# A change to a kernel

A Trainium2 kernel in Tile for eight cores. Each change is traced through the code before it is run; then its result is given, and at the end why.

## The inputs

From the reference program:

~~~python
kernel_name = 'mk_sandwich_d1_jaxref_r8_b0f2b5'
~~~

The reference program's inputs, by name, type and shape, before any split over the cores:

~~~text
L0_attn_x: bfloat16 [8, 256, 256]
L0_attn_Wq: bfloat16 [256, 256]
L0_attn_Wk: bfloat16 [256, 64]
L0_attn_Wv: bfloat16 [256, 64]
L0_attn_Wo: bfloat16 [256, 256]
L0_attn_b_out: bfloat16 [256]
L0_ffn_w_router: bfloat16 [8, 256]
L0_ffn_wg: bfloat16 [8, 640, 256]
L0_ffn_wu: bfloat16 [8, 640, 256]
L0_ffn_wd: bfloat16 [8, 256, 640]
L0_ffn_sg: bfloat16 [2, 640, 256]
L0_ffn_su: bfloat16 [2, 640, 256]
L0_ffn_sd: bfloat16 [2, 256, 640]
~~~

## The kernel

This version passes the check below.

~~~python
import numpy as np
import concourse.bass as bass
from concourse import mybir
F32 = mybir.dt.float32
BF = mybir.dt.bfloat16
H16 = mybir.dt.float16
ACT = mybir.ActivationFunctionType
ALU = mybir.AluOpType
AX = mybir.AxisListType
T, D, NH, NG, HD = 256, 256, 32, 8, 8
E, I = 8, 640
PMAX = 60000.0
HOLD = 15
FALLBACK = True
SCALE = 1.0 / np.sqrt(8.0)
NEG = -1.0e30
def input_shard_spec():
    return {"L0_attn_x": (("core_a", "core_b", "hbm"), None, None)}
def _consts():
    h = np.zeros((128, 1664), np.float32)
    h[:, 0:128] = np.eye(128)
    inv = 1.0 / 10000.0 ** (np.arange(0, HD, 2, dtype=np.float32) / HD)
    fr = np.outer(np.arange(T, dtype=np.float32), inv)
    p = np.arange(128)
    h[:, 128:128 + T] = np.cos(fr).T[p % 4]
    h[:, 128 + T:128 + 2 * T] = np.sin(fr).T[p % 4] * np.where(p % 8 < 4, -1.0, 1.0)[:, None]
    for k in range(4):
        h[:, 640 + 128 * k:768 + 128 * k] = ((p % 32) // 8 == k)[:, None]
        h[:, 1152 + 128 * k:1280 + 128 * k] = (p // 32 == k)[:, None]
    sel = np.zeros((128, 4, 128), np.float32)
    for j in range(4):
        for g in range(4):
            for d in range(8):
                sel[32 * g + 8 * j + d, j, 32 * g + d] = 1.0
    f = np.zeros((128, 142), np.float32)
    f[:, 0:128] = np.eye(128)
    for k in range(4):
        f[:, 128 + k] = (p % 32) // 8 == k
    f[:, 132] = p % 32 != 8
    f[:, 133] = -1.0 * (p % 32 == 8)
    for k in range(4):
        f[:, 134 + k] = p // 32 == k
    for tb in range(2):
        f[:, 138 + tb] = 1.0 / ((p + 128 * tb) * 2.0 ** -7 + 2.0 ** -14)
    b = np.zeros((128, 256), np.float32)
    b[:, 0:128] = np.where(p[None, :] > p[:, None], NEG, 0.0)
    b[:, 128:] = np.eye(128)
    return h, sel.reshape(128, 512), f, b
def kernel(tc, ins, outs):
    nc = tc.nc
    x_d = ins["L0_attn_x"]
    h_np, sel_np, f_np, b_np = _consts()
    import ml_dtypes
    ch_d = nc.inline_tensor(h_np.astype(np.float16), name="ch16")
    cs_d = nc.inline_tensor(sel_np.astype(np.float16), name="csel")
    cf_d = nc.inline_tensor(f_np, name="cf32")
    cb_d = nc.inline_tensor(b_np.astype(ml_dtypes.bfloat16), name="cbf")
    SYNC = mybir.DependencyInfo(mybir.DependencyClass.Sync, mybir.DependencyReason.DATA)
    with tc.sbuf_pool(name="w", bufs=1) as wp, tc.sbuf_pool(name="wk", bufs=3) as wk, \
            tc.psum_pool(name="ps", bufs=3) as ps:
        BUFS = {"s2": 3, "ms": 1, "pv": 1}
        def P(shape, dt, tag):
            return ps.tile(shape, dt, tag=tag, name=tag, bufs=BUFS[tag])
        def S2():
            return P([128, 2, 512], F32, "s2")
        MANUAL = {mybir.EngineType.PE, mybir.EngineType.Activation, mybir.EngineType.DVE, mybir.EngineType.Pool}
        msched = tc.manual_schedule(engines=MANUAL)
        msched.__enter__()
        res = wp.tile([128, 2, D + 2], BF, name="res")
        wz = wp.tile([128, 512], H16, name="wz")
        nc.vector.memset(wz[:], 0.0)
        wbank = P([128, 512], F32, "pv")
        def warm(n):
            for _ in range(n):
                nc.tensor.matmul(wbank[:], lhsT=wz[:, 0:128], rhs=wz[:], start=True, stop=True, skip_group_check=True)
        x_sb = wp.tile([128, 2, D], BF, name="x_sb")
        wq = wp.tile([128, 2, 256], BF, name="wq")
        wkk = wp.tile([128, 2, 64], BF, name="wkk")
        wv = wp.tile([128, 2, 64], BF, name="wv")
        ch = wp.tile([128, 640], H16, name="ch")
        cm = wp.tile([128, 2, 4, 128], H16, name="cm")
        cf = wp.tile([128, f_np.shape[1]], F32, name="cf")
        cb = wp.tile([128, 256], BF, name="cb")
        cs = wp.tile([128, 4, 128], H16, name="cs")
        wo = wp.tile([128, 2, 256], BF, name="wo")
        bo = wp.tile([1, 256], BF, name="bo")
        wr = wp.tile([8, 256], BF, name="wr")
        nc.sync.dma_start(out=x_sb[:, 0, :], in_=x_d[0, 0:128])
        nc.scalar.dma_start(out=wkk[:], in_=ins["L0_attn_Wk"].rearrange("(k p) c -> p k c", p=128))
        nc.sync.dma_start(out=wq[:], in_=ins["L0_attn_Wq"].rearrange("(k p) c -> p k c", p=128))
        nc.scalar.dma_start(out=ch[:], in_=ch_d[:, 0:640])
        nc.sync.dma_start(out=x_sb[:, 1, :], in_=x_d[0, 128:256])
        nc.scalar.dma_start(out=cm[:].rearrange("p a j t -> p (a j t)"), in_=ch_d[:, 640:1664])
        nc.sync.dma_start(out=wv[:], in_=ins["L0_attn_Wv"].rearrange("(k p) c -> p k c", p=128))
        def late_loads():
            nc.gpsimd.dma_start(out=wo[:], in_=ins["L0_attn_Wo"].rearrange("(k p) c -> p k c", p=128))
            nc.gpsimd.dma_start(out=bo[:], in_=ins["L0_attn_b_out"].rearrange("(o c) -> o c", o=1))
            nc.gpsimd.dma_start(out=cf[:], in_=cf_d[:, :])
            nc.gpsimd.dma_start(out=cb[:], in_=cb_d[:, :])
            nc.gpsimd.dma_start(out=wr[:], in_=ins["L0_ffn_w_router"][:, :])
            nc.gpsimd.dma_start(out=cs[:].rearrange("p j m -> p (j m)"), in_=cs_d[:, :])
        identh = ch[:, 0:128]
        cosT = ch[:, 128:128 + T]
        sinT = ch[:, 128 + T:128 + 2 * T]
        ident32 = cf[:, 0:128]
        lo = cf[:, 138:140]
        maskb = cb[:, 0:128]
        identb = cb[:, 128:256]
        nc.scalar.preload_act_table(ACT.Exp)
        nhalf = wp.tile([128, 2], F32, name="nhalf")
        nc.gpsimd.memset(nhalf[:], -0.5)
        econ = wp.tile([128, 8], F32, name="econ")
        nc.gpsimd.memset(econ[:], float(np.exp(1.0)))
        va = wp.tile([128, 2, NG, 9], H16, name="va")
        nc.gpsimd.memset(va[:, :, :, 8:9], 1.0)
        ones = wp.tile([1, 128], BF, name="ones")
        nc.gpsimd.memset(ones[:], 1.0)
        onec = wp.tile([128, 1], BF, name="onec")
        nc.gpsimd.memset(res[:, 1, D:D + 2], 0.0)
        nc.gpsimd.memset(onec[:], 1.0)
        rank = wp.tile([128, 8], F32, name="rank")
        for e in range(8):
            nc.gpsimd.memset(rank[:, e:e + 1], float(8 - e))
        warm(8)
        tri = wp.tile([128, 512], H16, name="tri")
        nc.gpsimd.memset(tri[:], 1.0)
        nc.gpsimd.affine_select(out=tri[:], in_=tri[:], pattern=[[0, 4], [1, 128]], compare_op=ALU.is_ge,
                                fill=0.0, base=0, channel_multiplier=-1)
        def ln_stats(src, name, keep=None):
            pool = wk if keep is None else wp
            mv = pool.tile([128, 2], F32, name=f"{name}mv{keep}")
            ve = pool.tile([128, 1], F32, name=f"{name}ve{keep}")
            rs = wk.tile([128, 1], F32, name=name + "rs")
            st = wk.tile([128, 6], F32, name=name + "st")
            first = nc.vector.bn_stats(out=st[:], in_=src)
            nc.vector.bn_aggr(out=mv[:], in_=st[:])
            nc.vector.tensor_scalar_add(out=ve[:], in0=mv[:, 1:2], scalar1=1e-5)
            nc.gpsimd.tensor_tensor(out=rs[:], in0=ve[:], in1=nhalf[:, 0:1], op=ALU.pow)
            if keep is not None:
                xmv[keep], xve[keep] = mv, ve
            return mv, rs, first
        xmv, xve = {}, {}
        wqk = wp.tile([128, 2, 2, 2, 256], BF, name="wqk")
        xnT = wp.tile([128, 2, T], H16, name="xnT")
        v1 = wq[:].rearrange("p k (h d) -> p k h d", d=8)
        kv = wkk[:].rearrange("p k (g d) -> p k g d", d=8)
        v2 = wqk[:, :, 1, 0, :].rearrange("p k (h d) -> p k h d", d=8)
        def ln1_apply(b, mv, rs):
            xn = wk.tile([128, D], H16, name="xn")
            nc.vector.tensor_scalar(out=xn[:], in0=x_sb[:, b, :], scalar1=mv[:, 0:1], scalar2=rs[:],
                                    op0=ALU.subtract, op1=ALU.mult)
            return xn
        def ln1_transpose(b, xn):
            tp = P([128, 2, 128], H16, "ms")
            for k in range(2):
                nc.tensor.transpose(tp[:, k, :], xn[:, 128 * k:128 * k + 128], identh)
            nc.scalar.copy(out=xnT[:, :, 128 * b:128 * b + 128], in_=tp[:])
        mv0, rs0, gate = ln_stats(x_sb[:, 0, :], "l1", 0)
        for k in range(2):
            wka = wqk[:, k, 0, 1, :].rearrange("p (g j d) -> p g j d", g=8, j=4)
            wkr = wqk[:, k, 1, 1, :].rearrange("p (g j d) -> p g j d", g=8, j=4)
            nc.vector.tensor_copy(out=wka, in_=kv[:, k].unsqueeze(2).broadcast_to([128, 8, 4, 8]))
            nc.gpsimd.tensor_copy(out=wkr[:, :, :, 0:4], in_=kv[:, k, :, 4:8].unsqueeze(2).broadcast_to([128, 8, 4, 4]))
            nc.gpsimd.tensor_copy(out=wkr[:, :, :, 4:8], in_=kv[:, k, :, 0:4].unsqueeze(2).broadcast_to([128, 8, 4, 4]))
        nc.scalar.copy(out=v2[:, :, :, 0:4], in_=v1[:, :, :, 4:8])
        nc.scalar.copy(out=v2[:, :, :, 4:8], in_=v1[:, :, :, 0:4])
        xn0 = ln1_apply(0, mv0, rs0)
        ln1_transpose(0, xn0)
        warm(1)
        mv1, rs1, _ = ln_stats(x_sb[:, 1, :], "l1", 1)
        xn1 = ln1_apply(1, mv1, rs1)
        late_loads()
        def tload(shape, name, src):
            t_ = wp.tile(shape, BF, name=name)
            i_ = nc.sync.dma_start_transpose(out=t_[:], in_=src)
            tc.add_manual_dep(i_.ins, gate.ins.name, SYNC, reason="weights after the first loads")
            return t_
        ffw = []
        for nm, e2 in [("s", 0)] + [("w", e) for e in range(4)]:
            g = tload([128, 2, 2 * I], f"{nm}g{e2}", ins[f"L0_ffn_{nm}g"][2 * e2:2 * e2 + 2].rearrange("e i h -> (e i) h"))
            u = tload([128, 2, 2 * I], f"{nm}u{e2}", ins[f"L0_ffn_{nm}u"][2 * e2:2 * e2 + 2].rearrange("e i h -> (e i) h"))
            d = tload([128, 5, 2 * D], f"{nm}d{e2}", ins[f"L0_ffn_{nm}d"][2 * e2:2 * e2 + 2].rearrange("e h i -> (e h) i"))
            ffw += [(g, u, d, 0), (g, u, d, 1)]
        qk = wp.tile([128, 2, 2, T], H16, name="qk")
        qbd = wp.tile([128, 2, 4, T], H16, name="qbd")
        kg = wp.tile([128, 2, 4, T], H16, name="kg")
        def project_pe(b):
            tsl = slice(128 * b, 128 * b + 128)
            pr = [P([128, 4, 128], F32, "pv"), S2()[:, 0, :].rearrange("p (a t) -> p a t", a=4)]
            for ar in (1, 0):
                for q in range(2):
                    for c in range(2):
                        for k in range(2):
                            w_ = wq[:, k, 128 * c:128 * c + 128] if (ar, q) == (0, 0) else wqk[:, k, ar, q, 128 * c:128 * c + 128]
                            nc.tensor.matmul(pr[ar][:, 2 * q + c, :], lhsT=w_, rhs=xnT[:, k, tsl], start=(k == 0), stop=(k == 1))
            return pr
        def rotary(b, pr):
            tsl = slice(128 * b, 128 * b + 128)
            r16 = wk.tile([128, 4, 128], H16, name="r16")
            nc.scalar.copy(out=r16[:], in_=pr[1])
            t1 = wk.tile([128, 4, 128], H16, name="t1")
            nc.vector.tensor_tensor(out=t1[:], in0=pr[0][:],
                                    in1=cosT[:, tsl].unsqueeze(1).broadcast_to([128, 4, 128]), op=ALU.mult)
            t2 = wk.tile([128, 4, 128], H16, name="t2")
            nc.vector.tensor_tensor(out=t2[:], in0=r16[:], in1=sinT[:, tsl].unsqueeze(1).broadcast_to([128, 4, 128]), op=ALU.mult)
            nc.vector.tensor_tensor(out=qk[:, :, :, tsl].rearrange("p q c t -> p (q c) t"), in0=t1[:], in1=t2[:], op=ALU.add)
            for hf in range(2):
                nc.vector.tensor_tensor(out=kg[:, hf, :, tsl], in0=qk[:, 1, hf, tsl].unsqueeze(1).broadcast_to([128, 4, 128]),
                                        in1=cm[:, 1], op=ALU.mult)
                nc.vector.tensor_tensor(out=qbd[:, hf, :, tsl], in0=qk[:, 0, hf, tsl].unsqueeze(1).broadcast_to([128, 4, 128]),
                                        in1=cm[:, 0], op=ALU.mult)
        def project_v():
            v = P([128, 2, 64], F32, "ms")
            for b in range(2):
                for k in range(2):
                    nc.tensor.matmul(v[:, b, :], lhsT=xnT[:, k, 128 * b:128 * b + 128], rhs=wv[:, k, :], start=(k == 0), stop=(k == 1))
            nc.scalar.copy(out=va[:, :, :, 0:8], in_=v[:].rearrange("p b (g d) -> p b g d", d=8))
        pr0 = project_pe(0)
        rotary(0, pr0)
        ln1_transpose(1, xn1)
        pr1 = project_pe(1)
        rotary(1, pr1)
        ctxT = wp.tile([128, 2, T], H16, name="ctxT")
        x1 = wp.tile([128, 2, D], F32, name="x1")
        xfT = wp.tile([128, 2, T], F32, name="xfT")
        xbT = wp.tile([128, 2, T], BF, name="xbT")
        every = wp.tile([128, 2, 8, D + 2], BF, name="every")
        okt = wp.tile([128, 2, NH], BF, name="okt")
        comb = wp.tile([128, 2, 8], F32, name="comb")
        sca = wp.tile([128, 2, 8], F32, name="sca")
        wrT = wp.tile([128, 2, 8], F32, name="wrT")
        acc = wp.tile([128, 2, D], F32, name="acc")
        jobs = [[(0, u // 4, u % 4, 0), (0, (u + 1) // 4, (u + 1) % 4, 0)] for u in range(0, 8, 2)]
        jobs += [[(1, u // 4, u % 4, 0), (1, u // 4, u % 4, 1)] for u in range(8)]
        pts, pvt = {}, {}
        def S(i):
            st = S2()
            for z, (tb, hf, gg, sb) in enumerate(jobs[i]):
                nc.tensor.matmul(st[:, z, :], lhsT=kg[:, hf, gg, 128 * sb:128 * sb + 128],
                                 rhs=qbd[:, hf, :, 128 * tb:128 * tb + 128], start=True, stop=True, skip_group_check=True)
            pt = wk.tile([128, 2, 512], H16, name="pt", bufs=6)
            nc.scalar.activation(out=pt[:], in_=st[:], func=ACT.Exp, scale=float(SCALE))
            z0 = 0 if tb == 0 else 1
            sel = pt[:, z0:2, :].rearrange("p z (j t) -> p (z j) t", j=4)
            if i in (1, 2, 3):
                sel = pt[:, 1, :].rearrange("p (j t) -> p j t", j=4)
                nc.vector.tensor_tensor(out=pt[:, 0, :], in0=pt[:, 0, :], in1=tri[:], op=ALU.mult)
                z0 = 1
            nc.gpsimd.affine_select(out=sel, in_=sel, pattern=[[0, 4 * (2 - z0)], [1, 128]], compare_op=ALU.is_ge,
                                    fill=0.0, base=0, channel_multiplier=-1)
            pts[i] = pt
        def fill(n):
            idle = S2()
            for _ in range(n):
                nc.tensor.matmul(idle[:, 0, :], lhsT=wz[:, 0:128], rhs=wz[:], start=True, stop=True, skip_group_check=True)
        def V(i):
            pt = pts[i]
            for z, (tb, hf, gg, sb) in enumerate(jobs[i]):
                if sb != tb:
                    continue
                if tb not in pvt:
                    pvt[tb] = P([128, NH, 9], F32, "pv")
                for j in range(4):
                    for s2 in range(tb + 1):
                        nc.tensor.matmul(pvt[tb][:, 16 * hf + 4 * gg + j, :], lhsT=pt[:, s2 if tb else z, 128 * j:128 * j + 128],
                                         rhs=va[:, s2, 4 * hf + gg, :], start=(s2 == 0), stop=(s2 == tb))
        def check(tb, rc):
            hi = wk.tile([128, NH], F32, name="hi")
            nc.vector.tensor_scalar(out=hi[:], in0=rc[:], scalar1=1.0 / PMAX, scalar2=None, op0=ALU.is_ge)
            nc.vector.scalar_tensor_tensor(out=okt[:, tb, :], in0=rc[:], scalar=lo[:, tb:tb + 1], in1=hi[:],
                                           op0=ALU.is_le, op1=ALU.mult)
        def post(tb, pv):
            tsl = slice(128 * tb, 128 * tb + 128)
            rc = wk.tile([128, NH], F32, name="rc")
            nc.vector.reciprocal(out=rc[:], in_=pv[:, :, 8])
            ctx = wk.tile([128, NH, 8], H16, name="ctx")
            nc.vector.tensor_tensor(out=ctx[:], in0=pv[:, :, 0:8], in1=rc[:].unsqueeze(2).broadcast_to([128, NH, 8]), op=ALU.mult)
            yield
            cp = P([128, 2, 128], H16, "ms")
            for k in range(2):
                nc.tensor.transpose(cp[:, k, :], ctx[:].rearrange("p h d -> p (h d)")[:, 128 * k:128 * k + 128], identh)
            nc.vector.tensor_copy(out=ctxT[:, :, tsl], in_=cp[:])
            yield
            ao = P([128, D], F32, "ms")
            nc.tensor.matmul(ao[:], lhsT=ones[:], rhs=bo[:], start=True, stop=False)
            for k in range(2):
                nc.tensor.matmul(ao[:], lhsT=ctxT[:, k, tsl], rhs=wo[:, k, :], start=False, stop=(k == 1))
            mv, rs, _ = ln_stats(ao[:], "l2")
            xa = wk.tile([128, D], F32, name="xa")
            sxa = wk.tile([128, 1], F32, name="sxa")
            nc.vector.scalar_tensor_tensor(out=xa[:], in0=ao[:], scalar=2.0 / D, in1=x_sb[:, tb, :], op0=ALU.mult, op1=ALU.mult,
                                           accum_out=sxa[:])
            mm = wk.tile([128, 1], F32, name="mm")
            nc.vector.scalar_tensor_tensor(out=mm[:], in0=mv[:, 0:1], scalar=-2.0, in1=xmv[tb][:, 0:1], op0=ALU.mult, op1=ALU.mult)
            cov2 = wk.tile([128, 1], F32, name="cov2")
            nc.vector.tensor_tensor(out=cov2[:], in0=sxa[:], in1=mm[:], op=ALU.add)
            yield
            t3 = wk.tile([128, 1], F32, name="t3")
            nc.vector.scalar_tensor_tensor(out=t3[:], in0=mv[:, 1:2], scalar=rs[:], in1=cov2[:], op0=ALU.mult, op1=ALU.add)
            v3 = wk.tile([128, 1], F32, name="v3")
            nc.vector.scalar_tensor_tensor(out=v3[:], in0=t3[:], scalar=rs[:], in1=xve[tb][:], op0=ALU.mult, op1=ALU.add)
            rs3 = wk.tile([128, 1], F32, name="rs3")
            nc.gpsimd.tensor_tensor(out=rs3[:], in0=v3[:], in1=nhalf[:, 0:1], op=ALU.pow)
            an = wk.tile([128, D], F32, name="an")
            nc.vector.tensor_scalar(out=an[:], in0=ao[:], scalar1=mv[:, 0:1], scalar2=rs[:], op0=ALU.subtract, op1=ALU.mult)
            nc.vector.tensor_tensor(out=x1[:, tb, :], in0=an[:], in1=x_sb[:, tb, :], op=ALU.add)
            yield
            xnf = wk.tile([128, D], F32, name="xnf")
            nc.vector.tensor_scalar(out=xnf[:], in0=x1[:, tb, :], scalar1=xmv[tb][:, 0:1], scalar2=rs3[:],
                                    op0=ALU.subtract, op1=ALU.mult)
            yield
            xl = S2()[:, 0, :]
            xp = xl[:, 0:256].rearrange("p (k t) -> p k t", k=2)
            for k in range(2):
                nc.tensor.transpose(xp[:, k, :], xnf[:, 128 * k:128 * k + 128], ident32)
            nc.vector.tensor_copy(out=xbT[:, :, tsl], in_=xp)
            nc.vector.tensor_copy(out=xfT[:, :, tsl], in_=xp)
            yield
            lg = xl[:, 256:264]
            for k in range(2):
                nc.tensor.matmul(lg, lhsT=xfT[:, k, tsl], rhs=wrT[:, k, :], start=(k == 0), stop=(k == 1))
            nl = wk.tile([128, 8], F32, name="nl")
            nc.vector.tensor_scalar_mul(out=nl[:], in0=lg, scalar1=-1.0)
            nc.gpsimd.tensor_tensor(out=sca[:, tb, :], in0=econ[:], in1=nl[:], op=ALU.pow)
            yield
            check(tb, rc)
        def router():
            sc = wk.tile([128, 2, 8], F32, name="sc")
            nc.vector.tensor_scalar_add(out=sc[:], in0=sca[:], scalar1=1.0)
            nc.vector.reciprocal(out=sc[:], in_=sc[:])
            cur = sc
            sels = []
            for r in range(2):
                mx = wk.tile([128, 2], F32, name="mx")
                nc.vector.reduce_max(out=mx[:], in_=cur[:], axis=AX.X)
                eq = wk.tile([128, 2, 8], F32, name="eq")
                nc.vector.tensor_tensor(out=eq[:], in0=cur[:], in1=mx[:].unsqueeze(2).broadcast_to([128, 2, 8]), op=ALU.is_equal)
                yield
                nc.vector.tensor_tensor(out=eq[:], in0=eq[:], in1=rank[:].unsqueeze(1).broadcast_to([128, 2, 8]), op=ALU.mult)
                k1 = wk.tile([128, 2], F32, name="k1")
                nc.vector.reduce_max(out=k1[:], in_=eq[:], axis=AX.X)
                oh = wk.tile([128, 2, 8], F32, name="oh")
                nc.vector.tensor_tensor(out=oh[:], in0=eq[:], in1=k1[:].unsqueeze(2).broadcast_to([128, 2, 8]), op=ALU.is_equal)
                sels.append((mx, oh))
                yield
                if r == 0:
                    cur = wk.tile([128, 2, 8], F32, name="cur2")
                    nc.vector.scalar_tensor_tensor(out=cur[:], in0=oh[:], scalar=-4.0, in1=sc[:], op0=ALU.mult, op1=ALU.add)
            tot = wk.tile([128, 2], F32, name="tot")
            nc.vector.tensor_tensor(out=tot[:], in0=sels[0][0][:], in1=sels[1][0][:], op=ALU.add)
            nc.vector.reciprocal(out=tot[:], in_=tot[:])
            sel = wk.tile([128, 2, 8], F32, name="sel")
            nc.vector.tensor_tensor(out=sel[:], in0=sels[0][1][:], in1=sels[1][1][:], op=ALU.add)
            yield
            nc.vector.tensor_tensor(out=sel[:], in0=sel[:], in1=sc[:], op=ALU.mult)
            nc.vector.tensor_tensor(out=comb[:], in0=sel[:], in1=tot[:].unsqueeze(2).broadcast_to([128, 2, 8]), op=ALU.mult)
        def step(g, n=1):
            for _ in range(n):
                next(g, None)
        ORDER = [(0, 0), (1, 0), (2, 0), (0, 1), (1, 1), (2, 1), (3, 0), (4, 0), (3, 1), (4, 1)]
        def ffn(order):
            act = {}
            chunks = [(tb, 2 * p + q, c) for p, tb in order for q in range(2) for c in range(5)]
            pend = []
            seen = []
            tails = []
            def down(tb, n):
                if n == 0:
                    return
                ns = (0, 1) if n == 1 else (n,)
                y = P([128, D], F32, "ms" if n > 1 and n % 2 else "pv")
                seen.append(n)
                for m in ns:
                    _, _, dT, q = ffw[m]
                    for c in range(5):
                        nc.tensor.matmul(y[:], lhsT=act[tb, m, c], rhs=dT[:, c, D * q:D * q + D],
                                         start=(m == ns[0] and c == 0), stop=(m == n and c == 4))
                if n == 1:
                    nc.vector.tensor_copy(out=acc[:, tb, :], in_=y[:])
                else:
                    nc.vector.scalar_tensor_tensor(out=acc[:, tb, :], in0=y[:], scalar=comb[:, tb, n - 2:n - 1],
                                                   in1=acc[:, tb, :], op0=ALU.mult, op1=ALU.add)
                if n == 9:
                    tails.append(final[0](tb))
            def gate_up(grp, s_, gu, m):
                a_ = wk.tile([128, 512], BF, name="act", bufs=20)
                nc.vector.tensor_tensor(out=a_[:, 0:m], in0=s_[:, 0:m], in1=gu[:, 1, 0:m], op=ALU.mult)
                for z, key in enumerate(grp):
                    act[key] = a_[:, 128 * z:128 * z + 128]
            prev = None
            for i in range(0, len(chunks), 4):
                gu = S2()
                grp = chunks[i:i + 4]
                for z, (tb, n, c) in enumerate(grp):
                    gT, uT, _, q = ffw[n]
                    for a, w in ((0, gT), (1, uT)):
                        for k in range(2):
                            nc.tensor.matmul(gu[:, a, 128 * z:128 * z + 128], lhsT=w[:, k, I * q + 128 * c:I * q + 128 * c + 128],
                                             rhs=xbT[:, k, 128 * tb:128 * tb + 128], start=(k == 0), stop=(k == 1))
                m = 128 * len(grp)
                s_ = wk.tile([128, 512], BF, name="silu")
                nc.scalar.activation(out=s_[:, 0:m], in_=gu[:, 0, 0:m], func=ACT.Silu)
                if prev:
                    gate_up(*prev)
                for t_ in tails:
                    step(t_)
                if pend and (i >= 4 * HOLD or i >= 24 and pend[0][1] < 2):
                    for _ in range(2 if len(pend) > 2 else 1):
                        down(*pend.pop(0))
                if prev:
                    for tb, n, c in prev[0]:
                        if c == 4:
                            pend.append((tb, n))
                prev = (grp, s_, gu, m)
                yield
            gate_up(*prev)
            for tb, n, c in prev[0]:
                if c == 4:
                    pend.append((tb, n))
            for key in pend:
                down(*key)
            for t_ in tails:
                for _ in t_:
                    pass
        final = [None]
        def exchange(every, res, f):
            with tc.collective(replica_groups=[list(range(8))], shared_outs=[every[:]], sems=2) as cc:
                def fin(tb):
                    mv, rs, _ = ln_stats(acc[:, tb, :], "l4")
                    yield
                    fn = wk.tile([128, D], F32, name="fn")
                    nc.vector.tensor_scalar(out=fn[:], in0=acc[:, tb, :], scalar1=mv[:, 0:1], scalar2=rs[:],
                                            op0=ALU.subtract, op1=ALU.mult)
                    nc.vector.tensor_tensor(out=res[:, tb, 0:D], in0=fn[:], in1=x1[:, tb, :], op=ALU.add)
                    cc.remote_dma_broadcast_einops(every[:, tb], res[:, tb, :], remote_sem=cc.sems[tb], repeat="R p f -> S p R f")
                    cc.wait_inc(cc.sems[tb], 16, acquire=[every[:, tb]])
                    nc.sync.dma_start(out=outs[0].rearrange("r (b p) d -> b p r d", p=128)[tb], in_=every[:, tb, :, 0:D])
                final[0] = fin
                for _ in f:
                    pass
        S(0)
        S(1)
        project_v()
        S(2)
        S(3)
        wrp = P([128, 2, 8], BF, "ms")
        for k in range(2):
            nc.tensor.transpose(wrp[:, k, :], wr[:, 128 * k:128 * k + 128], identb[0:8, 0:8])
        nc.vector.tensor_copy(out=wrT[:], in_=wrp[:])
        S(4)
        V(0)
        S(5)
        V(1)
        S(6)
        V(2)
        S(7)
        V(3)
        p0 = post(0, pvt[0])
        step(p0)
        S(8)
        step(p0)
        V(4)
        step(p0)
        S(9)
        V(5)
        step(p0)
        S(10)
        V(6)
        S(11)
        V(7)
        fill(2)
        V(8)
        fill(2)
        V(9)
        step(p0, 2)
        V(10)
        V(11)
        p1 = post(1, pvt[1])
        f = ffn(ORDER)
        ro = router()
        for n0, n1, nr in [(0, 1, 0), (1, 1, 0), (0, 1, 0), (0, 1, 0), (0, 1, 0), (1, 1, 0), (0, 0, 0), (0, 1, 0), (0, 1, 0),
                           (0, 0, 1), (0, 0, 1), (0, 0, 1), (0, 0, 1), (0, 0, 1), (0, 0, 1)]:
            step(p1, n1)
            step(f)
            step(p0, n0)
            step(ro, nr)
        okf = wp.tile([128, 1], F32, name="okf")
        nc.vector.reduce_sum(out=okf[:], in_=okt[:].rearrange("p a b -> p (a b)"), axis=AX.X)
        nc.vector.tensor_scalar(out=res[:, 0, D:D + 2], in0=okf[:].broadcast_to([128, 2]), scalar1=float(2 * NH), scalar2=None,
                                op0=ALU.not_equal)
        exchange(every, res, f)
        anyb = wp.tile([128, 1], BF, name="anyb")
        nc.vector.reduce_max(out=anyb[:], in_=every[:, 0, :, D], axis=AX.X)
        okp = P([1, 1], F32, "ms")
        nc.tensor.matmul(okp[:], lhsT=anyb[:], rhs=onec[:], start=True, stop=True)
        bad = wp.tile([1, 1], mybir.dt.int32, name="bad")
        nc.vector.tensor_copy(out=bad[:], in_=okp[:])
        msched.__exit__(None, None, None)
        def safe_attention(tb, kaug, pv):
            tsl = slice(128 * tb, 128 * tb + 128)
            nj = 4 if tb == 0 else 2
            for hf in range(2):
                mt = wp.tile([128, 4, 128], BF, name=f"m{tb}{hf}")
                nc.gpsimd.memset(mt[:], 0.0)
                for gg in range(4):
                    rows = slice(32 * gg, 32 * gg + 32)
                    for j0 in range(0, 4, nj):
                        s_ = S2()[:, 0, :].rearrange("p (j s) -> p j s", j=nj)
                        nc.tensor.matmul(s_[:, :, 128 * tb:128 * tb + 128], lhsT=identb,
                                         rhs=maskb.unsqueeze(1).broadcast_to([128, nj, 128]),
                                         start=True, stop=True, skip_group_check=True)
                        for jj in range(nj):
                            nc.tensor.matmul(s_[:, jj, :], lhsT=qbd[rows, hf, j0 + jj, tsl], rhs=qk[rows, 1, hf, 0:512 // nj],
                                             start=False, stop=True, skip_group_check=True)
                        nc.vector.reduce_max(out=mt[:, j0:j0 + nj, 32 * gg + 8], in_=s_, axis=AX.X)
                rp = P([128, 4, 128], F32, "ms")
                for j in range(4):
                    nc.tensor.matmul(rp[:, j, :], lhsT=cs[:, j, :], rhs=qk[:, 0, hf, tsl], start=True, stop=False)
                    nc.tensor.matmul(rp[:, j, :], lhsT=mt[:, j, :], rhs=identb, start=False, stop=True)
                qa = wk.tile([128, 4, 128], H16, name="qa")
                nc.scalar.copy(out=qa[:], in_=rp[:])
                for gg in range(4):
                    rows = slice(32 * gg, 32 * gg + 32)
                    pts = []
                    for sb in range(tb + 1):
                        st = S2()
                        nc.tensor.matmul(st[:, 0, :], lhsT=kaug[rows, hf, 128 * sb:128 * sb + 128], rhs=qa[rows],
                                         start=True, stop=True)
                        pt = wk.tile([128, 4, 128], H16, name="spt", bufs=6)
                        nc.scalar.activation(out=pt[:], in_=st[:, 0, :].rearrange("p (j t) -> p j t", j=4), func=ACT.Exp, scale=float(SCALE))
                        if sb == tb:
                            nc.gpsimd.affine_select(out=pt[:], in_=pt[:], pattern=[[0, 4], [1, 128]], compare_op=ALU.is_ge,
                                                    fill=0.0, base=0, channel_multiplier=-1)
                        pts.append(pt)
                    for j in range(4):
                        h = 16 * hf + 4 * gg + j
                        for sb in range(tb + 1):
                            nc.tensor.matmul(pv[:, h, :], lhsT=pts[sb][:, j, :], rhs=va[:, sb, 4 * hf + gg, :],
                                             start=(sb == 0), stop=(sb == tb))
        if FALLBACK:
            unsafe = nc.values_load(bad[0:1, 0:1], min_val=0, max_val=128)
            with tc.If(unsafe > 0, preferred_fallthrough_block=False, name="unsafe"):
                kaug = wp.tile([128, 2, T], H16, name="kaug")
                nc.vector.tensor_scalar(out=kaug[:], in0=qk[:, 1], scalar1=cf[:, 132:133], scalar2=cf[:, 133:134],
                                        op0=ALU.mult, op1=ALU.add)
                for tb in range(2):
                    pv = P([128, NH, 9], F32, "pv")
                    safe_attention(tb, kaug, pv)
                    for _ in post(tb, pv):
                        pass
                res2 = wp.tile([128, 2, D + 2], BF, name="res2")
                nc.vector.memset(res2[:, :, D:D + 2], 0.0)
                every2 = wp.tile([128, 2, 8, D + 2], BF, name="every2")
                for _ in router():
                    pass
                exchange(every2, res2, ffn(ORDER))
~~~

## The check

Each version is built for the chip and then run in the instruction-level simulator with its race detector on. The run must end, and the outputs must be finite and agree with the reference within bounds. A version can fail by a data race, a semaphore race, a deadlock, NaN or inf, wrong values, a read of memory that it has not written, or a refusal by the build. The simulator fills memory that was never written with NaN and refuses most reads of bytes that still belong to an earlier tile. Tile gives a tile its slot at its first write; tiles of one tag take their slots in the order in which the code first writes them, while other ready work may be reordered; a deadlock over slots is found when the kernel is built. The race detector takes semaphore waits and drains, with what follows from them, as order. Queue order serves between TensorE's matmuls and transposes, except in the row-tile case below; on another engine it does not order a compute instruction's write after an earlier compute instruction's read, whatever the distance. It also counts as data races, when nothing orders them, two engines on one PSUM bank and 32-partition quadrant, reads included; two matmuls from different row tiles of one tiling mode into one bank and quadrant; and two Pool instructions in which different Q7 cores both read or both write the same 16 partitions, the cores being counted from each operand's start partition. A wait on an engine's compute instruction covers its earlier compute instructions. Most reads of SBUF or PSUM bytes last written under another tensor's name are refused, padding included.

## Change 1, to the kernel above

~~~diff
--- before.py
+++ after.py
@@ -109,6 +109,8 @@
         nc.scalar.preload_act_table(ACT.Exp)
         nhalf = wp.tile([128, 2], F32, name="nhalf")
         nc.gpsimd.memset(nhalf[:], -0.5)
+        eps = wp.tile([128, 1], F32, name="eps")
+        nc.gpsimd.memset(eps[:], 1e-5)
         econ = wp.tile([128, 8], F32, name="econ")
         nc.gpsimd.memset(econ[:], float(np.exp(1.0)))
         va = wp.tile([128, 2, NG, 9], H16, name="va")
@@ -187,28 +189,30 @@
         def project_pe(b):
             tsl = slice(128 * b, 128 * b + 128)
             pr = [P([128, 4, 128], F32, "pv"), S2()[:, 0, :].rearrange("p (a t) -> p a t", a=4)]
-            for ar in (1, 0):
-                for q in range(2):
-                    for c in range(2):
+            for c in range(2):
+                for ar in (1, 0):
+                    for q in range(2):
                         for k in range(2):
                             w_ = wq[:, k, 128 * c:128 * c + 128] if (ar, q) == (0, 0) else wqk[:, k, ar, q, 128 * c:128 * c + 128]
-                            nc.tensor.matmul(pr[ar][:, 2 * q + c, :], lhsT=w_, rhs=xnT[:, k, tsl], start=(k == 0), stop=(k == 1))
+                            nc.tensor.matmul(pr[ar][:, 2 * c + q, :], lhsT=w_, rhs=xnT[:, k, tsl], start=(k == 0), stop=(k == 1))
             return pr
-        def rotary(b, pr):
+        def rotary(b, pr, hf):
             tsl = slice(128 * b, 128 * b + 128)
-            r16 = wk.tile([128, 4, 128], H16, name="r16")
-            nc.scalar.copy(out=r16[:], in_=pr[1])
-            t1 = wk.tile([128, 4, 128], H16, name="t1")
-            nc.vector.tensor_tensor(out=t1[:], in0=pr[0][:],
-                                    in1=cosT[:, tsl].unsqueeze(1).broadcast_to([128, 4, 128]), op=ALU.mult)
-            t2 = wk.tile([128, 4, 128], H16, name="t2")
-            nc.vector.tensor_tensor(out=t2[:], in0=r16[:], in1=sinT[:, tsl].unsqueeze(1).broadcast_to([128, 4, 128]), op=ALU.mult)
-            nc.vector.tensor_tensor(out=qk[:, :, :, tsl].rearrange("p q c t -> p (q c) t"), in0=t1[:], in1=t2[:], op=ALU.add)
-            for hf in range(2):
-                nc.vector.tensor_tensor(out=kg[:, hf, :, tsl], in0=qk[:, 1, hf, tsl].unsqueeze(1).broadcast_to([128, 4, 128]),
-                                        in1=cm[:, 1], op=ALU.mult)
-                nc.vector.tensor_tensor(out=qbd[:, hf, :, tsl], in0=qk[:, 0, hf, tsl].unsqueeze(1).broadcast_to([128, 4, 128]),
-                                        in1=cm[:, 0], op=ALU.mult)
+            r16 = wk.tile([128, 2, 128], H16, name="r16")
+            nc.scalar.copy(out=r16[:], in_=pr[1][:, 2 * hf:2 * hf + 2, :])
+            t1 = wk.tile([128, 2, 128], H16, name="t1")
+            nc.vector.tensor_tensor(out=t1[:], in0=pr[0][:, 2 * hf:2 * hf + 2, :],
+                                    in1=cosT[:, tsl].unsqueeze(1).broadcast_to([128, 2, 128]), op=ALU.mult)
+            t2 = wk.tile([128, 2, 128], H16, name="t2")
+            nc.vector.tensor_tensor(out=t2[:], in0=r16[:], in1=sinT[:, tsl].unsqueeze(1).broadcast_to([128, 2, 128]), op=ALU.mult)
+            nc.vector.tensor_tensor(out=qk[:, :, hf, tsl], in0=t1[:], in1=t2[:], op=ALU.add)
+            for g2 in range(2):
+                nc.vector.tensor_tensor(out=kg[:, hf, 2 * g2:2 * g2 + 2, tsl],
+                                        in0=qk[:, 1, hf, tsl].unsqueeze(1).broadcast_to([128, 2, 128]),
+                                        in1=cm[:, 1, 2 * g2:2 * g2 + 2], op=ALU.mult)
+                if g2 == 0:
+                    nc.vector.tensor_tensor(out=qbd[:, hf, :, tsl], in0=qk[:, 0, hf, tsl].unsqueeze(1).broadcast_to([128, 4, 128]),
+                                            in1=cm[:, 0], op=ALU.mult)
         def project_v():
             v = P([128, 2, 64], F32, "ms")
             for b in range(2):
@@ -216,10 +220,10 @@
                     nc.tensor.matmul(v[:, b, :], lhsT=xnT[:, k, 128 * b:128 * b + 128], rhs=wv[:, k, :], start=(k == 0), stop=(k == 1))
             nc.scalar.copy(out=va[:, :, :, 0:8], in_=v[:].rearrange("p b (g d) -> p b g d", d=8))
         pr0 = project_pe(0)
-        rotary(0, pr0)
+        rotary(0, pr0, 0)
+        rotary(0, pr0, 1)
         ln1_transpose(1, xn1)
         pr1 = project_pe(1)
-        rotary(1, pr1)
         ctxT = wp.tile([128, 2, T], H16, name="ctxT")
         x1 = wp.tile([128, 2, D], F32, name="x1")
         xfT = wp.tile([128, 2, T], F32, name="xfT")
@@ -304,19 +308,18 @@
             an = wk.tile([128, D], F32, name="an")
             nc.vector.tensor_scalar(out=an[:], in0=ao[:], scalar1=mv[:, 0:1], scalar2=rs[:], op0=ALU.subtract, op1=ALU.mult)
             nc.vector.tensor_tensor(out=x1[:, tb, :], in0=an[:], in1=x_sb[:, tb, :], op=ALU.add)
-            yield
             xnf = wk.tile([128, D], F32, name="xnf")
             nc.vector.tensor_scalar(out=xnf[:], in0=x1[:, tb, :], scalar1=xmv[tb][:, 0:1], scalar2=rs3[:],
                                     op0=ALU.subtract, op1=ALU.mult)
             yield
-            xl = S2()[:, 0, :]
-            xp = xl[:, 0:256].rearrange("p (k t) -> p k t", k=2)
+            xp = S2()[:, 0, 0:256] if tb == 0 else P([128, 256], F32, "ms")[:]
+            xp = xp.rearrange("p (k t) -> p k t", k=2)
             for k in range(2):
                 nc.tensor.transpose(xp[:, k, :], xnf[:, 128 * k:128 * k + 128], ident32)
             nc.vector.tensor_copy(out=xbT[:, :, tsl], in_=xp)
-            nc.vector.tensor_copy(out=xfT[:, :, tsl], in_=xp)
-            yield
-            lg = xl[:, 256:264]
+            nc.scalar.copy(out=xfT[:, :, tsl], in_=xp)
+            yield
+            lg = P([128, 8], F32, "pv")[:]
             for k in range(2):
                 nc.tensor.matmul(lg, lhsT=xfT[:, k, tsl], rhs=wrT[:, k, :], start=(k == 0), stop=(k == 1))
             nl = wk.tile([128, 8], F32, name="nl")
@@ -388,9 +391,9 @@
                 for z, key in enumerate(grp):
                     act[key] = a_[:, 128 * z:128 * z + 128]
             prev = None
-            for i in range(0, len(chunks), 4):
+            for i in list(range(0, len(chunks) - 4, 4)) + [len(chunks) - 4, len(chunks) - 2]:
                 gu = S2()
-                grp = chunks[i:i + 4]
+                grp = chunks[i:i + (4 if i < len(chunks) - 4 else 2)]
                 for z, (tb, n, c) in enumerate(grp):
                     gT, uT, _, q = ffw[n]
                     for a, w in ((0, gT), (1, uT)):
@@ -413,6 +416,7 @@
                             pend.append((tb, n))
                 prev = (grp, s_, gu, m)
                 yield
+            nc.scalar.preload_act_table(ACT.Sqrt)
             gate_up(*prev)
             for tb, n, c in prev[0]:
                 if c == 4:
@@ -426,11 +430,19 @@
         def exchange(every, res, f):
             with tc.collective(replica_groups=[list(range(8))], shared_outs=[every[:]], sems=2) as cc:
                 def fin(tb):
-                    mv, rs, _ = ln_stats(acc[:, tb, :], "l4")
+                    if tb == 0:
+                        mv, rs, _ = ln_stats(acc[:, tb, :], "l4")
+                    else:
+                        mv = wk.tile([128, 2], F32, name="l4mv")
+                        rs = wk.tile([128, 1], F32, name="l4sd")
+                        st = wk.tile([128, 6], F32, name="l4st")
+                        nc.vector.bn_stats(out=st[:], in_=acc[:, tb, :])
+                        nc.vector.bn_aggr(out=mv[:], in_=st[:])
+                        nc.scalar.activation(out=rs[:], in_=mv[:, 1:2], func=ACT.Sqrt, bias=eps[:])
                     yield
                     fn = wk.tile([128, D], F32, name="fn")
                     nc.vector.tensor_scalar(out=fn[:], in0=acc[:, tb, :], scalar1=mv[:, 0:1], scalar2=rs[:],
-                                            op0=ALU.subtract, op1=ALU.mult)
+                                            op0=ALU.subtract, op1=ALU.mult if tb == 0 else ALU.divide)
                     nc.vector.tensor_tensor(out=res[:, tb, 0:D], in0=fn[:], in1=x1[:, tb, :], op=ALU.add)
                     cc.remote_dma_broadcast_einops(every[:, tb], res[:, tb, :], remote_sem=cc.sems[tb], repeat="R p f -> S p R f")
                     cc.wait_inc(cc.sems[tb], 16, acquire=[every[:, tb]])
@@ -439,7 +451,9 @@
                 for _ in f:
                     pass
         S(0)
+        rotary(1, pr1, 0)
         S(1)
+        rotary(1, pr1, 1)
         project_v()
         S(2)
         S(3)
@@ -472,17 +486,17 @@
         V(8)
         fill(2)
         V(9)
-        step(p0, 2)
+        step(p0)
         V(10)
         V(11)
         p1 = post(1, pvt[1])
         f = ffn(ORDER)
         ro = router()
-        for n0, n1, nr in [(0, 1, 0), (1, 1, 0), (0, 1, 0), (0, 1, 0), (0, 1, 0), (1, 1, 0), (0, 0, 0), (0, 1, 0), (0, 1, 0),
-                           (0, 0, 1), (0, 0, 1), (0, 0, 1), (0, 0, 1), (0, 0, 1), (0, 0, 1)]:
+        for n1, n0, nr in [(1, 0, 0), (1, 0, 0), (1, 0, 0), (0, 1, 0), (1, 0, 0), (0, 0, 0), (1, 0, 0), (0, 1, 0), (1, 0, 0),
+                           (1, 0, 0), (0, 0, 1), (0, 0, 1), (0, 0, 1), (0, 0, 1), (0, 0, 1)]:
             step(p1, n1)
+            step(p0, n0)
             step(f)
-            step(p0, n0)
             step(ro, nr)
         okf = wp.tile([128, 1], F32, name="okf")
         nc.vector.reduce_sum(out=okf[:], in_=okt[:].rearrange("p a b -> p (a b)"), axis=AX.X)
~~~

### Trace

1. Hunks, in order.
 - `eps`: a new [128,1] F32 tile in `wp`, written by a Pool memset.
 - `project_pe`: the loops become c, ar, q, and the output index becomes `2 * c + q`.
 - `rotary`: takes `hf`; `r16`, `t1` and `t2` shrink to two slices; `kg` is written in two halves.
 - Calls: `rotary(0, pr0, 0)` and `rotary(0, pr0, 1)` follow `project_pe(0)`; block 1's two calls move behind `S(0)` and `S(1)`.
 - `post`: one yield is dropped, `xp` uses tag s2 or ms, the `xfT` copy goes to ScalarE, and `lg` gets its own pv tile.
 - `ffn`: the last group of four becomes two groups of two, and a Sqrt table preload is added.
 - `fin`: for tb 1, Sqrt on ScalarE and then a divide.
 - Driver: `step(p0, 2)` becomes `step(p0)`, and the tuple list is rewritten as (n1, n0, nr).

2. Rotary indices. Slice 2c+q holds half c, with q=0 for Q and q=1 for K. `pr[0][:, 2 * hf:2 * hf + 2, :]` therefore yields (Q,K) of half hf, and the destination `qk[:, :, hf, tsl]` has q as its middle dimension. Shapes are [128,2,128] on each side. `kg[:, hf, 2 * g2:...]` covers gg 0-1 and then 2-3, while `qbd` is written whole at g2=0. Every element is still produced.

3. Does the late block-1 rotary starve a slot? Tag s2 has three slots: pr0[1] in the first, pr1[1] in the second, S(0) in the third. S(1) wants the first, whose readers are the two `r16` copies of block 0, both earlier on ScalarE. S(2) takes the third, released by the Exp of S(0); `rotary(1, pr1, 1)`, which the code places before S(2), releases the second. Tag pv: pr1[0] is last read by the `t1` multiply of that call, and pvt[0] is first written in V(0), later. S(0) to S(3) are tb 0 jobs with sb 0, so they need only block 0 of `kg` and `qbd`. S(4) is the first to need block 1, and both calls precede it. No cycle results.

4. Segments of `post` after the change: A rc/ctx; B cp; C ao to cov2; D t3 to xnf; E xp; F lg/nl/sca; G check. That makes seven.
 For p0: A after V(3), B after S(8), C after V(4), D after V(5), E after V(9). The n0 ones in the list are at trips 3 and 7, giving F and G.
 For p1: the n1 ones are at trips 0, 1, 2, 4, 6, 8, 9, which is seven, A through G. Both generators finish and both halves of `sca` and `okt` are written; p1's F is trip 8, before any router trip.

5. The pv tag with the new `lg`. p0's F at trip 3 allocates pv; the previous holder pvt[1] is read by p1's A at trip 0, so it is released. The `down` for n=1 may come from i=24, trip 6 on, and p1's `lg` from trip 8; each is drained by a VectorE instruction issued right after its matmuls, in the same code order. ms: `ao` of p1 is last read in D (trip 4) and `xp` comes at trip 6. [128,256] F32 is 1 KiB, within a bank. The two readers of `xp`, VectorE and ScalarE, share a bank of one tensor, and Tile serializes such a pair.

6. Is `xbT` ready for the FFN? Trip 0 runs `step(f)` with tb 0 chunks; p0's E already ran. ORDER begins with three pairs of tb 0, that is 30 chunks, so tb 1 first appears at chunk 30, in the group i=28, trip 7. p1's E is trip 6, and within each trip p1 is stepped before f. The write precedes the read.

7. Router count. Segments of `router`: for each r there are two yields, one after the first `eq` and one after `sels.append`, giving four; one more follows `sel` = sum. Five yields make six segments, and the sixth holds
 `nc.vector.tensor_tensor(out=comb[:], in0=sel[:], in1=tot...)`.
 The old list's second row is six times `(0, 0, 1)`, so `step(ro, nr)` ran six times. The new second row is `(1, 0, 0)` followed by five `(0, 0, 1)`; the first row of nine has nr=0 throughout. The router is thus advanced five times: sc/mx/eq; k1/oh; cur2/mx/eq; k1/oh; tot/sel. It stops at the yield before `comb`.

8. Does anything else drain `ro`? After the loop come `okf`, the flag write and `exchange(every, res, f)`, whose body is `for _ in f: pass`; that exhausts f only. `ro` is not mentioned again. The other `router()` call is a fresh generator inside `tc.If(unsafe > 0 ...)`, after the main exchange. `comb = wp.tile(...)` is only a declaration, with no memset anywhere.

9. Who reads `comb` first? In `down`, n=1 uses a plain copy. For n≥2: `scalar=comb[:, tb, n - 2:n - 1]`. The loop gives 15 trips of f, i=0 to 56; the condition `i >= 4 * HOLD` is i ≥ 60, so the first such `down` issues from the sixteenth step, inside `exchange`. At that point no instruction has written `comb` in program order. VectorE reads it as a per-partition scalar for every routed expert of both blocks, whatever the input. The read is of bytes never written; if allowed to run on, the NaN fill would reach `acc` and the output.

10. Remaining places. `chunks` has 100 entries; starts are 0 to 92 by four, then 96 and 98 with two each, so all are covered once. `act[key]` slices of 128z fit. `fin` for tb 1: Sqrt of var with `bias=eps[:]`, eps=1e-5 written at the start, then (x-mean) divided by the standard deviation, equal in value to the earlier power form. The Trainium skill on ScalarE states that a load is placed before an activation whose set is not active, so Sqrt after Silu is served. `l4st` keeps its shape under its tag, and `l4mv` and `l4sd` are new small tags.

11. Weighing. Slots, indices and the tail arithmetic hold. The one certain fault is the router driven five times where six are needed, so `comb` has no writer before `down` reads it. This occurs on every schedule. The form expected first is a read of never-written memory, by the builder finding a tile without a prior write or by the simulator; NaN is the runner-up label.

Verdict before the run: it reads memory that it has not written, or goes out of bounds (chance of passing: 3 in 100).

### Result

The version read memory that it had not written, or went out of bounds.

~~~text
concourse.bass_interp.WorkerFailure: Worker process crashed during simulation: 1 (exit code 1), 2 (exit code 1), 3 (exit code 1), 4 (exit code 1), 5 (exit code 1), 6 (exit code 1), 7 (exit code 1), 8 (exit code 1)
Worker 1 raised RuntimeError: Attempt to read data for sbuf tensor comb_302 (id: 70) accessed memory that's uninitialized
(The other workers' errors are in this exception's `raised`, and on stderr.)
~~~

## Trying a fix

Steps 7 to 9 found this fault: the uninitialized sbuf tensor `comb_302` is `comb`, whose only main-path write is the router's sixth segment, never reached in five advances. All eight workers stop. The repair advances `ro` at trip 9, after `sca` is complete, without another `step(f)`.

~~~diff
--- before.py
+++ after.py
@@ -494,5 +494,5 @@
         ro = router()
         for n1, n0, nr in [(1, 0, 0), (1, 0, 0), (1, 0, 0), (0, 1, 0), (1, 0, 0), (0, 0, 0), (1, 0, 0), (0, 1, 0), (1, 0, 0),
-                           (1, 0, 0), (0, 0, 1), (0, 0, 1), (0, 0, 1), (0, 0, 1), (0, 0, 1)]:
+                           (1, 0, 1), (0, 0, 1), (0, 0, 1), (0, 0, 1), (0, 0, 1), (0, 0, 1)]:
             step(p1, n1)
             step(p0, n0)
~~~

Trips 9 to 14 now give six router advances, so `comb` is written before the sixteenth `step(f)` inside `exchange`. Both halves of `sca` are issued by trip 8, ahead of the first advance. The number of f steps stays 15, and no tile or slot is added. The risk left is a fault hidden so far in the parts after `comb`: the two short groups, the Sqrt and divide tail, or the exchange; their counts appear sound. Chance of passing: 87 in 100.

The patched version stopped with an error in the simulator.

~~~text
concourse.bass_interp.WorkerFailure: Worker process crashed during simulation: 1 (exit code 1), 2 (exit code 1), 3 (exit code 1), 4 (exit code 1), 5 (exit code 1), 6 (exit code 1), 7 (exit code 1), 8 (exit code 1)
Worker 1 raised NotImplementedError: DVE TensorScalarPtr wait:S[Activation_88]>=50 out=[dt.float32@fn_1342_set:[[256, 128], [1, 256]]] in=[dt.float32@acc_305_set+256:[[512, 128], [1, 256]], dt.float32@l4mv_1336_set:[[2, 128], [1, 1]], dt.float32@l4sd_1337_set:[[1, 128], [1, 1]]] op0=AluOpType.subtract reverse0=False op1=AluOpType.divide reverse1=False apply_transpose=False is_tensor_scalar_addr=False is_scalar_tensor_tensor=False is_tensor_tensor_scan=False negate_second_output=False  update:S[DVE_88]++1 layer=timed_kernel: divide has no VectorE implementation on trn2 (neuron-cc rejects it); u [cut]
(The other workers' errors are in this exception's `raised`, and on stderr.)
~~~

### A second try, on top of the first

The run shows that the first fault is gone: no read of `comb` is reported, and a second fault that it hid now shows. The message names a VectorE tensor_scalar with `op1` divide, writing `fn_1342` from `acc_305` at offset 256, `l4mv_1336` and `l4sd_1337`. Offset 256 is block 1 of `acc`, so this is `fin(1)`, where change 1 wrote `ALU.mult if tb == 0 else ALU.divide`. VectorE on trn2 has no divide; the message's tail is cut. Step 10 judged the value only, not the operation. The repair must supply the inverse deviation as a factor. A VectorE `reciprocal`, which the kernel already uses in place on `sc` and `tot`, turns `rs` into it after the Sqrt; the last operation becomes mult for both blocks. No other printed line uses divide, and the fallback shares `fin`.

~~~diff
--- before.py
+++ after.py
@@ -440,8 +440,9 @@
                         nc.vector.bn_aggr(out=mv[:], in_=st[:])
                         nc.scalar.activation(out=rs[:], in_=mv[:, 1:2], func=ACT.Sqrt, bias=eps[:])
+                        nc.vector.reciprocal(out=rs[:], in_=rs[:])
                     yield
                     fn = wk.tile([128, D], F32, name="fn")
                     nc.vector.tensor_scalar(out=fn[:], in0=acc[:, tb, :], scalar1=mv[:, 0:1], scalar2=rs[:],
-                                            op0=ALU.subtract, op1=ALU.mult if tb == 0 else ALU.divide)
+                                            op0=ALU.subtract, op1=ALU.mult)
                     nc.vector.tensor_tensor(out=res[:, tb, 0:D], in0=fn[:], in1=x1[:, tb, :], op=ALU.add)
                     cc.remote_dma_broadcast_einops(every[:, tb], res[:, tb, :], remote_sem=cc.sems[tb], repeat="R p f -> S p R f")
~~~

Subtract followed by mult already runs in `fin(0)`, and `reciprocal` runs elsewhere in the kernel. Tile orders Sqrt, reciprocal and multiply through `rs`, and the product equals the quotient up to rounding. The new instruction allocates nothing, and its wait on ScalarE closes no cycle, since the Sqrt needs only `mv` and `eps`. What remains is the broadcast and output part of block 1, which the change did not otherwise touch. Chance of passing: 91 in 100.

The patched version passed the check.

The run confirms that six router advances write `comb` in time and that `fin(1)` with `reciprocal` and mult stays within bounds; the patched version was not run on a chip. The patch cures both faults. It gives up only the divide: one more VectorE instruction now stands between the Sqrt and the multiply. The Sqrt, the late rotary and the split last group stay. The fallback's shared `fin` needs no further mending.

## Why change 1 failed

The check's rule decides the first fault: most reads of never-written memory are refused, VectorE's read of `comb` here among them. Before the change, the second row's six `(0, 0, 1)` entries protected `comb`, since they took `ro` to its end before `exchange` resumed `f`.

The second fault falls under an operation rule, given by the simulator's message: VectorE on trn2 has no divide. Before the change `fin` took the inverse deviation from Pool's `pow` and used mult for both blocks.

By the code a chip would be harmed by the first fault too: routed experts would be weighted by whatever bytes lay in that slot (not run). For the second, the message says that neuron-cc rejects the operation.

The trace in hindsight. The forecast was right for the failing version. Step 7 decided it by counting six router segments against five `(0, 0, 1)` entries; step 8 showed that `ro` is never resumed, and step 9 placed the first read at i = 60.

Step 11 left open whether builder or simulator would object; it was the simulator. Its "The one certain fault" is false: the divide was a second one, and "the tail arithmetic" did not hold as written. Step 10 compared values without asking whether VectorE has the operation. The build accepted `ALU.divide`, and the read of `comb` stopped the failing run before `fin(1)`; the first try's run then met it.

Steps 3, 5 and 6, on slots and on `xbT`, are supported by the patched version, which keeps those lines, and so is the Sqrt with `bias=eps[:]`.

To carry over. When a hand-written schedule of generator steps is edited, count each generator's yields plus one against the steps it receives, a later loop that drains it included, and check that each segment holding a write runs before the first reader that needs it. Then go on past the first fault found, and ask of each newly used operation whether its engine has it, not only whether its value is right.
